# A change to a kernel

A Trainium2 kernel in raw Bass. Each change is traced through the code before it is run; then its result is given, and at the end why.

## The inputs

From the reference program:

~~~python
kernel_name = 'mk_audio_tower_d1_tok_audfeat512_r4_f85d8a'
~~~

The reference program's inputs, by name, type and shape:

~~~text
x: float32 [8, 375, 128]
L0_tok_W_z: float32 [128, 128, 2]
L0_tok_b_z: float32 [128]
L0_tok_W_f: float32 [128, 128, 2]
L0_tok_b_f: float32 [128]
L0_tok_W_o: float32 [128, 128, 2]
L0_tok_b_o: float32 [128]
L0_attn_pos_emb: float32 [511, 128]
L0_attn_ln_w: float32 [128]
L0_attn_ln_b: float32 [128]
L0_attn_Wq: float32 [128, 128]
L0_attn_bq: float32 [128]
L0_attn_Wk: float32 [128, 128]
L0_attn_bk: float32 [128]
L0_attn_Wv: float32 [128, 128]
L0_attn_bv: float32 [128]
L0_attn_Wo: float32 [128, 128]
L0_attn_bo: float32 [128]
L0_attn_Wp: float32 [128, 128]
L0_attn_pos_bias_u: float32 [128]
L0_attn_pos_bias_v: float32 [128]
L0_ffn_gate_w: float32 [128, 16]
L0_ffn_routing_bias: float32 [16]
L0_ffn_w1: float32 [16, 128, 1365]
L0_ffn_w2: float32 [16, 128, 1365]
L0_ffn_w3: float32 [16, 1365, 128]
L0_ffn_sw1: float32 [128, 1365]
L0_ffn_sw2: float32 [128, 1365]
L0_ffn_sw3: float32 [1365, 128]
~~~

## The kernel

This version passes the check below. Parts that the changes do not touch are left out, as marked.

~~~python
from contextlib import ExitStack
import numpy as np
import concourse.bass as bass
from concourse import mybir
F32 = mybir.dt.float32
F32R = mybir.dt.float32r
I32 = mybir.dt.int32
U32 = mybir.dt.uint32
ALU = mybir.AluOpType
ACT = mybir.ActivationFunctionType
AX = mybir.AxisListType
P = 128
B = 8
T_IN = 375
T = T_IN - 1
NT = 3
TP = NT * P
T_LAST = T - (NT - 1) * P
X_LAST = T_IN - (NT - 1) * P
D = 128
NH = 8
HD = D // NH
NPAIR = NH // 2
NPOS = 511
POSW = NPOS + 1
E = 16
TOPK = 4
F = 1365
FC = (F + P - 1) // P
F_LAST = F - (FC - 1) * P
EPS = 1e-5
UNITS = NH * NT
NTILES = B * NT
GT = 2 * P
ROUTED = (B * T * TOPK + E * (GT - 1)) // GT
ROUTED += ROUTED % 2
SHARED = NTILES * P // GT
READ, LOW = 4, 1
PAIRS = (FC + 1) // 2
ROW = D + 16
AT_W, AT_E, AT_ID = D, D + TOPK, D + 2 * TOPK
REGION = -(-(B * T + GT) // GT) * GT
ZERO_ROW = E * REGION
DUMP_ROW = ZERO_ROW + GT
XG_ROWS = DUMP_ROW + NT * P * TOPK
F_PAD = -(-F // 8) * 8
def parts_of(piece):
    if piece < 4:
        half = (F + 1) // 2
        return [(P, slice(0, half) if piece % 2 == 0 else slice(half, F))]
    half = (FC + 1) // 2 * D
    if piece == 4:
        return [(P, slice(0, half))]
    return [(P, slice(half, (FC - 1) * D)), (F_LAST, slice((FC - 1) * D, FC * D))]
class Steps:
    def __init__(self, engine, sem, alone=None):
        self.engine, self.sem, self.alone, self.base, self.n = engine, sem, alone, 0, 0
    def did(self, instruction):
        instruction.then_inc(self.sem, 1)
        self.n += 1
    def settle(self, alone=None):
        wait(self.engine, self.sem, self.base + self.n, alone or self.alone)
    def enter(self, i, per_turn):
        self.outer = self.base + self.n
        self.base, self.n = self.outer + i * per_turn, 0
    def leave(self, turns, per_turn):
        assert self.n == per_turn, (self.n, per_turn)
        self.base, self.n = self.outer + turns * per_turn, 0
def wait(engine, sem, value, alone=None):
    if not (isinstance(value, int) and value <= 0):
        engine.wait_ge(sem, value)
        if alone is not None and not isinstance(value, int):
            engine.sem_inc(alone, 1)
POS_TWICE = (10, 13, 16, 19)
POS_AT = {s: [s - 4 + sum(s > t for t in POS_TWICE) + i for i in range(2 if s in POS_TWICE else 1)] for s in range(4, 24)}
def side_jobs(prev, nxt):
    jobs = []
    if nxt:
        jobs += [(0, "q", 0), (1, "k", 0), (2, "v", 0), (3, "sqv", 0), (6, "sk", 0), (7, "squ", 0), (8, "sqv", 1),
                 (10, "sqv", 2), (11, "sk", 1), (13, "squ", 1), (16, "sqv", 3), (17, "sk", 2), (19, "squ", 2),
                 (24, "sk", 3), (25, "squ", 3)]
    if prev:
        jobs += [(4, "rt", 0), (5, "rb", 0), (9, "wo", 0), (12, "x2t", 0), (14, "gate", 0), (18, "count", 0)]
    return sorted(jobs, key=lambda j: j[0])
J_NEXT, J_PREV = len(side_jobs(False, True)), len(side_jobs(True, False))
J_FULL = J_NEXT + J_PREV
LOOP = B - 3
def jobs_before(b):
    if isinstance(b, int) and b <= 0:
        return J_NEXT * (b + 1)
    if isinstance(b, int) and b == B:
        return 2 * J_NEXT + (B - 2) * J_FULL + J_PREV
    return 2 * J_NEXT + (b - 1) * J_FULL
def build(nc, a, out):
    ctx = ExitStack()
    with ctx:
        address = {}
        def sb(name, shape, dt=F32):
            address[name] = -(-nc.sbuf_base // 32) * 32
            return ctx.enter_context(nc.sbuf_tensor(name, shape, dt))
        def sem(name):
            return ctx.enter_context(nc.semaphore(name))
        bank = [ctx.enter_context(nc.psum_tensor(f"bank{i}", [P, 512], F32)) for i in range(8)]
        pos_dram = nc.dram_tensor("pos_scores", (NH, TP * POSW), F32).ap()
        xg_dram = nc.dram_tensor("dispatched_x", (XG_ROWS, ROW), F32).ap()
        xs_dram = nc.dram_tensor("shared_x", (NTILES * P, D), F32).ap()
        sum_dram = nc.dram_tensor("token_sums", (NTILES * P + GT, D), F32).ap()
# ... lines 108 to 126 left out
        def early(shape):
            n = int(np.prod(shape[1:]))
            flat = arena[:, used[0]:used[0] + n]
            used[0] += n
            if len(shape) == 2:
                return flat
            return flat.rearrange("p (a b) -> p a b", a=shape[1])
# ... lines 134 to 145 left out
        HX = sb("HX", [P, B, TP])
# ... lines 147 to 195 left out
        before = sb("before", [P, NT + 1, E])
# ... lines 197 to 218 left out
        def over(host, floats, name, shape, dt=F32):
            return nc.alloc_sbuf_tensor_at(name, shape, dt, offset=address[host] + 4 * floats)
# ... lines 221 to 248 left out
        var_ready, rstd_ready = sem("var_ready"), sem("rstd_ready")
        n2_ready, n2_ps, hn_ready = sem("n2_ready"), sem("n2_ps"), sem("hn_ready")
        hx_ready, hx_done = sem("hx_ready"), sem("hx_done")
        misc_ps, misc_free = sem("misc_ps"), sem("misc_free")
# ... lines 253 to 280 left out
        def shifted(h, t):
            base = pos_dram[h:h + 1, 0:TP * POSW]
            return bass.AP(base.tensor, base.offset + T + t * P * NPOS, [[NPOS, P], [1, T]])
        block = ctx.enter_context(nc.Block())
        N_SMALL = 3 + 5 + 2 + 9 + 4
        @block.sync
        def _(sp):
# ... lines 288 to 302 left out
            def load_x(b):
                wait(sp, xT_ps, b)
                sp.dma_start(x_in[:, 0:NT - 1, :], a["x"][bass.ds(b, 1), 0:(NT - 1) * P, :].rearrange(
                    "o (t p) d -> p (o t) d", p=P)).then_inc(x_loaded, 16)
                sp.dma_start(x_in[0:X_LAST, NT - 1, :], a["x"][bass.ds(b, 1), (NT - 1) * P:T_IN, :].rearrange(
                    "o p d -> (o p) d")).then_inc(x_loaded, 16)
            load_x(0)
            with sp.Fori(1, B) as b:
                load_x(b)
            def write_pos(b, h):
                wait(sp, pos_sb, UNITS * b + NT * h + NT, sp_gate)
                wait(sp, pos_read[h % 4], 16 * NT * (2 * b - 1 + h // 4))
                sp.dma_start(pos_rows[:, h, :].rearrange("(t p) w -> p t w", p=P), pos_out[:, h % 2, :, :]).then_inc(
                    pos_written[h % 2], 16)
            def read_pos(b, h):
                wait(sp, scored, UNITS * b + NT * (h - 3))
                wait(sp, pos_written[h % 2], 16 * (4 * b + h // 2 + 1))
                for t in range(NT):
                    sp.dma_start(pos_in[:, h % 4, t, :], shifted(h, t)).then_inc(pos_read[h % 4], 16)
# ... lines 322 to 340 left out
            sp_body(0, True, False, True)
            with sp.Fori(1, 1 + LOOP) as b:
                sp_body(b, True, True, True)
            sp_body(B - 2, True, True, True)
            sp_body(B - 1, True, True, False)
            def load_weights(w, s, w1, w2, w3a, w3b):
                wait(sp, w1_lo_ready, 2 * (w - 1))
                sp.dma_start(raw1[s][:, :], w1).then_inc(w_loaded[s], 16)
                wait(sp, w23_lo_ready, 4 * (w - 2) + 2)
                sp.dma_start(raw2[s][:, :], w2).then_inc(w_loaded[s], 16)
                wait(sp, w23_lo_ready, 4 * (w - 1))
                sp.dma_start(raw3[s][:, 0:F3 - D].rearrange("p (c d) -> p c d", d=D), w3a).then_inc(w_loaded[s], 16)
                sp.dma_start(raw3[s][0:F_LAST, F3 - D:F3], w3b).then_inc(w_loaded[s], 16)
            def load_routed_weights(w, s):
                e = sp.value_load(table[0:1, 0, bass.ds(w - 1, 1)], min_val=0, max_val=E - 1)
                load_weights(w, s, a["ffn_w1"][bass.ds(e, 1), :, :].rearrange("o d f -> (o d) f"),
                             a["ffn_w2"][bass.ds(e, 1), :, :].rearrange("o d f -> (o d) f"),
                             a["ffn_w3"][bass.ds(e, 1), 0:(FC - 1) * P, :].rearrange("o (c p) d -> p (o c) d", p=P),
                             a["ffn_w3"][bass.ds(e, 1), (FC - 1) * P:F, :].rearrange("o p d -> (o p) d"))
            def load_shared_x(j, s):
                wait(sp, xe_ps, j - 1)
                sp.dma_start(xe[:, s, :, 0:D], xs_dram[bass.ds(j * GT, GT), :].rearrange("(t p) d -> p t d", p=P)).then_inc(xe_loaded[s], 16)
            def load_routed_x(r, s):
                wait(sp, xe_ps, r + SHARED - 1, sp_gate)
                wait(sp, rows_known, r - 1, sp_gate)
                row = sp.value_load(table[0:1, 1, bass.ds(r, 1)], min_val=0, max_val=ZERO_ROW)
                sp.dma_start(xe[:, s, :, :], xg_dram[bass.ds(row, GT), :].rearrange("(t p) d -> p t d", p=P)).then_inc(xe_loaded[s], 16)
            def store_y(j, s):
                sp.wait_ge(y_rows_ready, j + 1)
                sp.dma_start(sum_dram[bass.ds(j * GT, GT), :].rearrange("(t p) d -> p t d", p=P), y_rows[:, s, :, :]).then_inc(y_stored, 16)
# ... lines 371 to 386 left out
            sp.dma_start(xg_dram[ZERO_ROW:ZERO_ROW + GT, :].rearrange("(t p) d -> p t d", p=P), pad_rows[:, :, :]).then_inc(pads_written, 16)
            with sp.Fori(1, SHARED // 2 - 1) as i:
                for s in range(2):
                    load_shared_x(2 * i + s + 2, s)
                    store_y(2 * i + s - 1, 1 - s)
            sp.wait_ge(pads_written, 16 * (E + 1))
            for j in range(SHARED - 2, SHARED + 2):
                load_routed_weights(j - SHARED + 3, (j + 1) % 2)
                load_routed_x(j + 2 - SHARED, j % 2)
                if j <= SHARED:
                    store_y(j - 1, (j - 1) % 2)
            with sp.Fori(1, ROUTED // 2 - 1) as i:
                for s in range(2):
                    load_routed_weights(2 * i + s + 3, 1 - s)
# ... lines 401 to 406 left out
        def _(pool):
            g = nc.gpsimd
            step = Steps(pool, pool_step, pool_gate)
            def pw(sem_, value):
                wait(pool, sem_, value, pool_gate)
# ... lines 412 to 456 left out
            def inverse_root(n):
                pw(var_ready, n + 1)
                step.did(g.tensor_scalar_add(vareps[:], mv[:, :, 1], EPS))
                step.settle()
                g.tensor_tensor(rstd[:], vareps[:], minus_half[:], ALU.pow).then_inc(rstd_ready, 1)
            def pool_mixer(b):
                inverse_root(2 * b)
                inverse_root(2 * b + 1)
                pw(hx_ready, b + 1)
                g.tensor_tensor(HX[:, bass.ds(b, 1), :].rearrange("p o (t d) -> p (o t) d", d=D),
                                hx_part[:].rearrange("p (t d) -> p t d", d=D),
                                bo_row[:, :].unsqueeze(1).to_broadcast([P, NT, D]), ALU.add).then_inc(hx_done, 1)
            def split(sem_, n, t, hi, lo, w):
                pw(sem_, n)
                g.tensor_tensor(lo[:, 0:w], t[:, 0:w], hi[:, 0:w].bitcast(F32), ALU.subtract).then_inc(split_ready, 1)
            pw(weights_in, 16 * N_SMALL)
            split(t_ready, 1, t_k, hi_k, lo_k, 512)
            PER = 2
            with pool.Fori(0, B) as b:
                step.enter(b, PER)
                pool_mixer(b)
            step.leave(B, PER)
            def diag(b, h):
                pw(av_done, NH * (b - 1) + h + 1)
                g.tensor_copy(v_diag[:, :, h, h * HD:(h + 1) * HD], v_rows[:, :, h * HD:(h + 1) * HD]).then_inc(v_diag_ready, 1)
            def copy_hn(b):
                pw(misc_ps, jobs_before(b - 2) + 3) if not isinstance(b, int) or b >= 1 else None
                pw(hn_ready, b + 1)
                g.tensor_copy(hnb[:, :], hnT[:, bass.ds(b * TP, TP)]).then_inc(hnb_ready, 1)
            def split_low(w, s, piece):
                pw(w_hi_ready, 6 * w + piece + 1)
                raw, hi, lo = (raw2, hi2, lo2) if piece < 4 else (raw3, hi3, lo3)
                for rows, part in parts_of(piece):
                    ins = g.tensor_tensor(lo[s][0:rows, part], raw[s][0:rows, part], hi[s][0:rows, part].bitcast(F32), ALU.subtract)
                ins.then_inc(w23_lo_ready, 1)
# ... lines 492 to 505 left out
                heads = list(range(NH - 3 if att else NH)) if nxt else []
                if nxt:
                    pw(misc_free, jobs_before(b) + 3)
                for h in heads[:3]:
                    diag(b + 1, h)
                if not att and prev:
                    for piece in range(2, 6):
                        split_low(0, 0, piece)
                if prev:
                    pw(slot_ready, b)
                    g.tensor_copy(H2[:, bass.ds(b - 1, 1), :].rearrange("p o (t d) -> p (o t) d", d=D), h2[:, :, :]).then_inc(h2_kept, 1)
                    for t in range(NT):
                        for k in range(TOPK):
                            c = t * TOPK + k
                            pool.indirect_dma_start(xg_dram[:, :], bass.IndirectOffsetOnAxis(slot_i[:, c:c + 1], 0),
                                                    x2_row[:, t, :], None).then_inc(scattered, 16)
                for h in heads[3:]:
                    diag(b + 1, h)
            PER = 1
            copy_hn(0)
            pool_body(-1, False, False, True)
            pool_body(0, True, False, True)
            with pool.Fori(1, 1 + LOOP) as b:
                step.enter(b - 1, PER)
                pool_body(b, True, True, True)
            step.leave(LOOP, PER)
            pool_body(B - 2, True, True, True)
            pool_body(B - 1, True, True, False)
            pool_body(B, False, True, False)
            def add_rows(r, s):
                pw(y_rows_ready, SHARED + r + 1)
                pw(y_added, 32 * r)
                for t in range(2):
                    pool.indirect_dma_start(sum_dram[:, :], bass.IndirectOffsetOnAxis(row_id[:, s, t:t + 1], 0),
                                            y_rows[:, s, t, :], None, compute_op=ALU.add).then_inc(y_added, 16)
            def pool_tile(r, s, split, add):
                for piece in (2, 3):
                    if split:
                        split_low(r + 2, s, piece)
                if split:
                    split_low(r + 2, s, 4)
                if add:
                    add_rows(r - 1, 1 - s)
                if split:
                    split_low(r + 2, s, 5)
            for piece in range(2, 6):
                split_low(1, 1, piece)
            pool_tile(0, 0, True, False)
            pw(y_stored, 16 * SHARED)
            pw(zeroed, 16)
            pool_tile(1, 1, True, True)
            with pool.Fori(1, ROUTED // 2 - 1) as i:
                for s in range(2):
                    pool_tile(2 * i + s, s, True, True)
            pool_tile(ROUTED - 2, 0, True, True)
            pool_tile(ROUTED - 1, 1, False, True)
            add_rows(ROUTED - 1, 1)
        @block.tensor
        def _(pe):
            mm, tr = nc.tensor.matmul, nc.tensor.transpose
            pe.wait_ge(weights_in, 16 * N_SMALL)
            pe.wait_ge(consts_ready, 1)
            raws = [gate_raw[:, i, :].rearrange("h (d k) -> h k d", k=2)[:, k, :] for i in range(3) for k in range(2)]
            raws += [att_raw[:, i, :] for i in range(5)]
            for n, raw in enumerate(raws):
                ins = tr(bank[n // 4][:, (n % 4) * P:(n % 4 + 1) * P], raw, ident[:])
                if n % 4 == 3 or n == len(raws) - 1:
                    ins.then_inc(setup_ps, 1)
            for t in range(4):
                rows = P if t < 3 else NPOS - 3 * P
                ins = tr(bank[3][:, t * P:t * P + rows], pos_raw[0:rows, t, :], ident[0:rows, 0:rows])
            ins.then_inc(setup_ps, 1)
            pe.wait_ge(setup_sb, 5)
            mm(bank[4][:, :], wT[:, 10, :], posT[:, :], start=True, stop=True).then_inc(setup_ps, 1)
            pe.wait_ge(split_ready, 1)
            for j in range(NPAIR):
                wait(pe, setup_sb, 5 + j)
                mm(bank[5][:, :], spread_k_hi[:, j, :], hi_k[:, :], start=True, stop=False)
                mm(bank[5][:, :], spread_k_lo[:, j, :], lo_k[:, :], start=False, stop=True).then_inc(setup_ps, 1)
            def pe_mixer(b):
                pe.wait_ge(x_loaded, 32 * b + 32)
                for t in range(NT):
                    rows = P if t < NT - 1 else X_LAST
                    ins = tr(bank[0][:, t * P:t * P + rows], x_in[0:rows, t, :], ident[0:rows, 0:rows])
                ins.then_inc(xT_ps, 1)
                pe.wait_ge(xT_sb, b + 1)
                for i in range(3):
                    mm(bank[1 + i][:, 0:T], wT[:, 2 * i, :], xT[:, 0:T], start=True, stop=False)
                    mm(bank[1 + i][:, 0:T], wT[:, 2 * i + 1, :], xT[:, 1:T_IN], start=False, stop=True).then_inc(conv_ps, 1)
                pe.wait_ge(hT_ready, b + 1)
                for t in range(NT):
                    ins = tr(bank[4][:, t * P:(t + 1) * P], hT[:, t * P:(t + 1) * P], ident[:])
                ins.then_inc(h_ps, 1)
                pe.wait_ge(n2_ready, b + 1)
                for t in range(NT):
                    ins = tr(bank[5][:, t * P:(t + 1) * P], n2[:, t, :], ident[:])
                ins.then_inc(n2_ps, 1)
            pe.wait_ge(setup_sb, 9)
            with pe.Fori(0, B) as b:
                pe_mixer(b)
            pe.wait_ge(hn_ready, B)
            mi = bank[7]
            def side(b, pos_in_list, name, j):
                index = jobs_before(b) + pos_in_list
                wait(pe, misc_free, index)
                if name == "q":
                    pe.wait_ge(hnb_ready, b + 2)
                    ins = mm(mi[:, 0:TP], wT[:, 6, :], hnb[:, :], start=True, stop=True)
                elif name == "k":
                    ins = mm(mi[:, 0:TP], wT[:, 7, :], hnb[:, :], start=True, stop=True)
                elif name == "v":
                    for t in range(NT):
                        ins = mm(mi[:, t * P:(t + 1) * P], hnb[:, t * P:(t + 1) * P], wT[:, 8, :], start=True, stop=True)
                elif name in ("sqv", "squ", "sk"):
                    hi, lo, sh, sl = {"sqv": (hi_qv, lo_qv, spread_q_hi, spread_q_lo),
                                      "squ": (hi_qu, lo_qu, spread_q_hi, spread_q_lo),
                                      "sk": (hi_k, lo_k, spread_k_hi, spread_k_lo)}[name]
                    if j == 0:
                        pe.wait_ge(split_ready, 3 * b + {"sqv": 5, "squ": 6, "sk": 7}[name])
                    mm(mi[:, 0:TP], sh[:, j, :], hi[:, 0:TP], start=True, stop=False)
                    ins = mm(mi[:, 0:TP], sl[:, j, :], lo[:, 0:TP], start=False, stop=True)
                elif name == "rt":
                    pe.wait_ge(inv_ready, b)
                    for t in range(NT):
                        ins = tr(mi[0:NH, t * P:(t + 1) * P], inv_rowsum[:].rearrange("p (h t) -> p t h", t=NT)[:, t, :], ident[:])
                elif name == "rb":
                    ins = mm(mi[:, 0:TP], head_rows[:, :], inv_T[:, :], start=True, stop=True)
                elif name == "wo":
                    for t in range(NT):
                        ins = mm(mi[:, t * P:(t + 1) * P], oT[:, t * P:(t + 1) * P], wT[:, 9, :], start=True, stop=True)
                elif name == "x2t":
                    pe.wait_ge(x2_ready, b)
                    for t in range(NT):
                        ins = tr(mi[:, t * P:(t + 1) * P], x2[:, t, :], ident[:])
                elif name == "gate":
                    for t in range(NT):
                        ins = mm(mi[:, t * E:(t + 1) * E], x2T[:, t * P:(t + 1) * P], gate_w[:, :], start=True, stop=True)
                elif name == "count":
                    pe.wait_ge(chosen_ready, b)
                    flat = chosen[:, :, :].rearrange("p t e -> p (t e)")
                    mm(mi[:, 0:NT * E], tri[:, :], flat, start=True, stop=True)
                    ins = mm(mi[:, NT * E:2 * NT * E], ones[:, :], flat, start=True, stop=True)
                ins.then_inc(misc_ps, 1)
            def pe_body(b, att, prev, nxt):
                jobs = side_jobs(prev, nxt)
                where = {(name, j): i for i, (_, name, j) in enumerate(jobs)}
                started = not (isinstance(b, int) and b <= 0)
                for s in range(UNITS + 2):
                    u = UNITS * b + s
                    for i, (at, name, j) in enumerate(jobs):
                        if at == s:
                            side(b, i, name, j)
                    if (att and s < UNITS - 1) or (nxt and s == UNITS - 1):
                        h, t = (s + 1) // NT % NH, (s + 1) % NT
                        pair, half = h // 2, 64 * (h % 2)
                        wait(pe, scored, u)
                        if h % 2 == 0 and t == 0 and s == UNITS - 1:
                            pe.wait_ge(misc_free, jobs_before(b) + where["squ", 0] + 1)
                        elif pair == NPAIR - 1 and h % 2 == 0 and t == 0:
                            pe.wait_ge(misc_free, jobs_before(b))
                        mm(bank[(s + 1) % 2][:, 0:T], qu_stack[half:half + 64, pair, t * P:(t + 1) * P],
                           k_stack[half:half + 64, pair, 0:T], start=True, stop=True).then_inc(content_ps, 1)
                    if nxt:
                        for m in POS_AT.get(s, []):
                            h1, t1 = m // NT, m % NT
                            pair, half = h1 // 2, 64 * (h1 % 2)
                            if m % (2 * NT) == 0:
                                pe.wait_ge(misc_free, jobs_before(b) + where["sqv", pair] + 1)
                            wait(pe, pos_sb, UNITS * (b + 1) + m - 1)
                            mm(bank[2 + m % 2][:, :], qv_stack[half:half + 64, pair, t1 * P:(t1 + 1) * P],
                               p_stack[half:half + 64, pair, :], start=True, stop=True).then_inc(pos_ps, 1)
                    if (att and 1 <= s < UNITS) or (s == 0 and started):
                        wait(pe, probs_ready, u)
                        wait(pe, probsT_sb, u - 2)
                        for c in range(NT):
                            ins = tr(bank[4 + (s + 1) % 2][:, c * P:(c + 1) * P], probs[:, (s + 1) % 2, c * P:(c + 1) * P], ident[:])
                        ins.then_inc(probsT_ps, 1)
                    if (att and s >= 5 and s % NT == 2 and s < UNITS) or (s == 2 and started):
                        gh = NH * b + (s - 5) // NT
# ... lines 685 to 695 left out
            pe_body(0, True, False, True)
            with pe.Fori(1, 1 + LOOP) as b:
                pe_body(b, True, True, True)
            pe_body(B - 2, True, True, True)
            pe_body(B - 1, True, True, False)
            pe_body(B, False, True, False)
            def chunks(c):
                return [k for k in (2 * c, 2 * c + 1) if k < FC]
            def width(k):
                return P if k < FC - 1 else F_LAST
            def transposes(j, s, n):
                pe.wait_ge(xe_loaded[s], 16 * n)
                wait(pe, x_ready, j)
                for t in range(2):
                    ins = tr(bank[6][:, t * P:(t + 1) * P], xe[:, s, t, 0:D], ident[:])
                ins.then_inc(xe_ps, 1)
            def y_transposes(j, s):
                wait(pe, y_sb, j + 1)
                wait(pe, y_rows_ready, j)
                for t in range(2):
                    ins = tr(bank[7][:, t * P:(t + 1) * P], yT[:, s, t * P:(t + 1) * P], ident[:])
                ins.then_inc(yT_ps, 1)
            def up(s, c, first_bank, hi, lo, sem_):
                for i, k in enumerate(chunks(c)):
                    dst = bank[first_bank + c % 2][0:width(k), i * GT:(i + 1) * GT]
                    cols_ = slice(k * P, k * P + width(k))
                    mm(dst, hi[:, cols_], x_hi[:, s, :], start=True, stop=False)
                    mm(dst, hi[:, cols_], x_lo[:, s, :], start=False, stop=False)
                    ins = mm(dst, lo[:, cols_], x_hi[:, s, :], start=False, stop=True)
                ins.then_inc(sem_, 1)
            def down(j, s, ws, w, c):
                if c == 0:
                    wait(pe, y_sb, j - 1)
                    if w is not None:
                        wait(pe, w23_lo_ready, 4 * w + 3)
                if c == (FC + 1) // 4 and w is not None:
                    wait(pe, w23_lo_ready, 4 * w + 4)
                pe.wait_ge(g_lo_ready, PAIRS * j + c + 1)
                for i, k in enumerate(chunks(c)):
                    dst, rows = bank[4 + s][:, 0:GT], width(k)
                    wh, wl = hi3[ws][0:rows, k * D:(k + 1) * D], lo3[ws][0:rows, k * D:(k + 1) * D]
                    gh, gl = (x_[0:rows, c % 2, i * GT:(i + 1) * GT] for x_ in (g_hi, g_lo))
                    mm(dst, wh, gh, start=k == 0, stop=False)
                    mm(dst, wh, gl, start=False, stop=False)
                    ins = mm(dst, wl, gh, start=False, stop=k == FC - 1)
                ins.then_inc(down_ps, 1)
            def tile(j, s, ws, w, prev_ws, after):
                first = isinstance(j, int) and j == 0
                wait(pe, x_ready, j + 1)
                for c in range(PAIRS):
                    if w is not None and c == 0:
                        pe.wait_ge(w1_lo_ready, 2 * w + 2)
                    wait(pe, silu_ready, PAIRS * j + c - 1)
                    up(s, c, 0, hi1[ws], lo1[ws], a_ps)
                    if w is not None and c == 0:
                        pe.wait_ge(w23_lo_ready, 4 * w + 2)
                    wait(pe, product_ready, PAIRS * j + c - 1)
                    up(s, c, 2, hi2[ws], lo2[ws], b_ps)
                    if c >= 2:
                        down(j, s, ws, w, c - 2)
                    elif not first:
                        down(j - 1, 1 - s, prev_ws, None, PAIRS - 2 + c)
                    if c == 1 and after is not None:
                        transposes(j + 1, 1 - s, after)
                    if c == 3 and not first:
                        y_transposes(j - 1, 1 - s)
            pe.wait_ge(scored, UNITS * B)
            pe.wait_ge(pos_sb, UNITS * B)
            pe.wait_ge(probsT_sb, UNITS * B)
            pe.wait_ge(oT_copied, B)
            pe.wait_ge(misc_free, jobs_before(B))
            transposes(0, 0, 1)
            tile(0, 0, 0, 0, 0, 1)
            tile(1, 1, 0, None, 0, 2)
            with pe.Fori(1, SHARED // 2) as i:
                for s in range(2):
                    tile(2 * i + s, s, 0, None, 0, i + 1 + s)
            tile(SHARED, 0, 1, 1, 0, SHARED // 2 + 1)
            tile(SHARED + 1, 1, 0, 2, 1, SHARED // 2 + 2)
            HALF = (SHARED + ROUTED) // 2
            with pe.Fori(SHARED // 2 + 1, HALF - 1) as i:
                for s in range(2):
                    tile(2 * i + s, s, 1 - s, 2 * i + s - SHARED + 1, s, i + 1 + s)
            tile(2 * HALF - 2, 0, 1, ROUTED - 1, 0, HALF)
            tile(2 * HALF - 1, 1, 0, ROUTED, 1, None)
            down(2 * HALF - 1, 1, 0, None, PAIRS - 2)
            down(2 * HALF - 1, 1, 0, None, PAIRS - 1)
            y_transposes(2 * HALF - 1, 1)
        @block.scalar
        def _(act):
            f = nc.scalar.activation
            step = Steps(act, act_step)
            pe_ready = setup_ps
            for n in range(3):
                act.wait_ge(pe_ready, n + 1)
                w = 4 if n < 2 else 3
                nc.scalar.copy(wT[:, 4 * n:4 * n + w, :].rearrange("p a b -> p (a b)"), bank[n][:, 0:w * P]).then_inc(setup_sb, 1)
            act.wait_ge(pe_ready, 4)
            act.wait_ge(consts_ready, 1)
            nc.scalar.copy(posT[:, 0:NPOS], bank[3][:, 0:NPOS]).then_inc(setup_sb, 1)
            act.wait_ge(weights_in, 16 * N_SMALL)
            step.did(nc.scalar.mul(qbias[:, :], cols[:, 5:7], -0.25))
            step.did(nc.scalar.mul(fz[:, 0:1], cols[:, 3:4], -0.25))
            step.settle()
            f(qbias[:, :], qbias[:, :], ACT.Identity, bias=fz[:, 0:1]).then_inc(setup_sb, 1)
            act.wait_ge(pe_ready, 5)
            nc.scalar.copy(hi_k[:, :], bank[4][:, :])
            nc.scalar.copy(t_k[:, :], bank[4][:, :]).then_inc(t_ready, 1)
            for j in range(NPAIR):
                act.wait_ge(pe_ready, 6 + j)
                nc.scalar.copy(p_stack[:, j, :], bank[5][:, :]).then_inc(setup_sb, 1)
            def act_mixer(b):
                act.wait_ge(xT_ps, b + 1)
                nc.scalar.copy(xT[:, 0:T_IN], bank[0][:, 0:T_IN]).then_inc(xT_sb, 1)
                for i, fn in enumerate((ACT.Tanh, ACT.Sigmoid, ACT.Sigmoid)):
                    act.wait_ge(conv_ps, 3 * b + i + 1)
                    if i == 0:
                        wait(act, hT_ready, b)
                    f(gates[:, i, :], bank[1 + i][:, 0:T], fn, bias=cols[:, i:i + 1]).then_inc(conv_sb, 1)
                act.wait_ge(n2_ps, b + 1)
                f(hnT[:, bass.ds(b * TP, TP)], bank[5][:, 0:TP], ACT.Identity, bias=cols[:, 8:9],
                  scale=cols[:, 7:8]).then_inc(hn_ready, 1)
            act_mixer(0)
            with act.Fori(1, B) as b:
                act_mixer(b)
            mi = bank[7]
            def act_side(b, i, name, j):
                n = jobs_before(b) + i
                if name == "q":
                    act.wait_ge(misc_ps, n + 1)
                    wait(act, split_ready, 3 * b + 4)
                    f(hi_qv[:, :], mi[:, 0:TP], ACT.Identity, bias=qbias[:, 1:2], scale=-0.25)
                    f(t_qv[:, :], mi[:, 0:TP], ACT.Identity, bias=qbias[:, 1:2], scale=-0.25).then_inc(t_ready, 1)
                    f(hi_qu[:, :], mi[:, 0:TP], ACT.Identity, bias=qbias[:, 0:1], scale=-0.25)
                    f(t_qu[:, :], mi[:, 0:TP], ACT.Identity, bias=qbias[:, 0:1], scale=-0.25).then_inc(misc_free, 1)
                elif name == "k":
                    act.wait_ge(misc_ps, n + 1)
                    f(hi_k[:, 0:TP], mi[:, 0:TP], ACT.Identity, bias=cols[:, 4:5])
                    f(t_k[:, 0:TP], mi[:, 0:TP], ACT.Identity, bias=cols[:, 4:5]).then_inc(misc_free, 1)
                elif name in ("sqv", "squ", "sk"):
                    act.wait_ge(misc_ps, n + 1)
                    dst = {"sqv": qv_stack, "squ": qu_stack, "sk": k_stack}[name]
                    nc.scalar.copy(dst[:, j, :], mi[:, 0:TP]).then_inc(misc_free, 1)
                elif name == "x2t":
                    act.wait_ge(misc_ps, n + 1)
                    nc.scalar.copy(x2T[:, :], mi[:, 0:TP]).then_inc(misc_free, 1)
            def act_body(b, att, prev, nxt):
                jobs = side_jobs(prev, nxt)
                for s in range(UNITS + 2):
                    u = UNITS * b + s
                    if nxt:
                        for m in POS_AT.get(s - 1, []):
                            h1, t1 = m // NT, m % NT
                            act.wait_ge(pos_ps, UNITS * (b + 1) + m + 1)
                            if t1 == 0:
                                wait(act, pos_written[h1 % 2], 16 * (4 * (b + 1) + h1 // 2))
                            nc.scalar.copy(pos_out[:, h1 % 2, t1, 1:POSW], bank[2 + m % 2][:, 0:NPOS]).then_inc(pos_sb, 1)
                    for i, (at, name, j) in enumerate(jobs):
                        if at == s:
                            act_side(b, i, name, j)
                    if att and s < UNITS:
                        act.wait_ge(scored, u + 1)
                        wait(act, probsT_ps, u - 1)
                        if s == 0:
                            wait(act, inv_ready, b)
                        f(probs[:, s % 2, 0:T], score[:, s % 2, :], ACT.Exp, bias=least[:, s % 2:s % 2 + 1], scale=-1.0,
                          accum_out=rowsum[:, s:s + 1]).then_inc(probs_ready, 1)
                    if s == 3 and prev:
                        act.wait_ge(av_done, NH * b)
                        nc.scalar.copy(oT_raw[:, :], bank[6][:, 0:TP]).then_inc(oT_copied, 1)
                    if s == 16 and prev:
                        act.wait_ge(shift_ready, b)
                        f(exp_v[:, :, :], shifted_v[:, :, :], ACT.Exp).then_inc(exp_ready, 1)
            act_body(-1, False, False, True)
            act_body(0, True, False, True)
            with act.Fori(1, 1 + LOOP) as b:
                act_body(b, True, True, True)
            act_body(B - 2, True, True, True)
            act_body(B - 1, True, True, False)
            act_body(B, False, True, False)
            def split_high(w, s, piece, loads):
                if piece == 0:
                    act.wait_ge(w_loaded[s], 64 * loads)
                raw, hi = ((raw1, hi1), (raw2, hi2), (raw3, hi3))[piece // 2]
                for rows, part in parts_of(piece):
                    ins = nc.scalar.copy(hi[s][0:rows, part], raw[s][0:rows, part])
                ins.then_inc(w_hi_ready, 1)
            def g_high(j, s, c):
                act.wait_ge(product_ready, PAIRS * j + c + 1)
                wait(act, down_ps, PAIRS * j + c - 1)
                rows, w = (P, 2 * GT) if 2 * c + 1 < FC else (F_LAST, GT)
                nc.scalar.copy(g_hi[0:rows, c % 2, 0:w], product[0:rows, c % 2, 0:w]).then_inc(g_hi_ready, 1)
            def x_high(j, s):
                act.wait_ge(xe_ps, j + 1)
                wait(act, b_ps, PAIRS * (j - 1))
                nc.scalar.copy(x_hi[:, s, :], bank[6][:, 0:GT]).then_inc(x_hi_ready, 1)
            def copy_yT(j, s):
                act.wait_ge(down_ps, PAIRS * (j + 1))
                wait(act, yT_ps, j - 1)
                nc.scalar.copy(yT[:, s, :], bank[4 + s][:, 0:GT]).then_inc(y_sb, 1)
            def act_tile(j, s, split, loads, nxt):
                first = isinstance(j, int) and j == 0
                for c in range(PAIRS):
                    rows, w = (P, 2 * GT) if 2 * c + 1 < FC else (F_LAST, GT)
                    act.wait_ge(a_ps, PAIRS * j + c + 1)
                    wait(act, product_ready, PAIRS * j + c - 1)
                    f(act_a[0:rows, c % 2, 0:w], bank[c % 2][0:rows, 0:w], ACT.Silu).then_inc(silu_ready, 1)
                    if c > 0:
                        g_high(j, s, c - 1)
                    elif not first:
                        g_high(j - 1, 1 - s, PAIRS - 1)
                    if c == 2 and not first:
                        copy_yT(j - 1, 1 - s)
                    if c == 2 and nxt:
                        x_high(j + 1, 1 - s)
                    if split is not None:
                        split_high(split, s, c, loads)
            for i in range(2):
                act.wait_ge(pos_written[i], 16 * NH * B // 2)
            for piece in range(6):
                split_high(0, 0, piece, 1)
            x_high(0, 0)
            act_tile(0, 0, None, None, True)
            act_tile(1, 1, None, None, True)
            with act.Fori(1, SHARED // 2 - 1) as i:
                for s in range(2):
                    act_tile(2 * i + s, s, None, None, True)
            act_tile(SHARED - 2, 0, None, None, True)
            act_tile(SHARED - 1, 1, 1, 1, True)
            HALF = (SHARED + ROUTED) // 2
            with act.Fori(SHARED // 2, HALF - 1) as i:
                for s in range(2):
                    act_tile(2 * i + s, s, 2 * i + s - SHARED + 2, i - SHARED // 2 + 2, True)
            act_tile(2 * HALF - 2, 0, ROUTED, ROUTED // 2 + 1, True)
            act_tile(2 * HALF - 1, 1, None, None, False)
            g_high(2 * HALF - 1, 1, PAIRS - 1)
            copy_yT(2 * HALF - 1, 1)
        @block.vector
        def _(dve):
            v = nc.vector
            step = Steps(dve, dve_step)
            def norm_stats(srcs):
                for t, src in enumerate(srcs):
                    step.did(v.bn_stats(stats[:, t, :], src))
                step.settle(dve_gate)
                for t in range(NT):
                    ins = v.bn_aggr(mv[:, t, :], stats[:, t, :])
                    if t == NT - 1:
                        ins.then_inc(var_ready, 1)
            def normalise(dst, srcs, n, sem_):
                dve.wait_ge(rstd_ready, n + 1)
                for t, src in enumerate(srcs):
                    ins = v.tensor_scalar(dst[:, t, :], src, mv[:, t, 0:1], rstd[:, t:t + 1], ALU.subtract, ALU.mult)
                    if sem_ is None:
                        step.did(ins)
                if sem_ is not None:
                    ins.then_inc(sem_, 1)
            def dve_mixer(b):
                dve.wait_ge(conv_sb, 3 * b + 2)
                step.did(v.scalar_tensor_tensor(out=fz[:, :], in0=gates[:, 1, :], scalar=1.0, in1=gates[:, 0, :],
                                                op0=ALU.subtract, op1=ALU.mult))
                step.settle()
                step.did(v.tensor_tensor_scan(cell[:, :], gates[:, 1, :], fz[:, :], 0.0, ALU.mult, ALU.subtract))
                step.settle()
                dve.wait_ge(conv_sb, 3 * b + 3)
                v.tensor_tensor(hT[:, 0:T], cell[:, :], gates[:, 2, :], ALU.mult).then_inc(hT_ready, 1)
                dve.wait_ge(h_ps, b + 1)
                h_rows = [bank[4][:, t * P:(t + 1) * P] for t in range(NT)]
                x1_rows = [x1[:, t, :] for t in range(NT)]
                norm_stats(h_rows)
                normalise(x1, h_rows, 2 * b, None)
                step.settle()
                norm_stats(x1_rows)
                wait(dve, hx_done, b)
                v.tensor_tensor(hx_part[:, :], bank[4][:, 0:TP], x1[:, :, :].rearrange("p t d -> p (t d)"), ALU.add).then_inc(hx_ready, 1)
                wait(dve, n2_ps, b)
                normalise(n2, x1_rows, 2 * b + 1, n2_ready)
            dve.wait_ge(consts_ready, 1)
            dve.wait_ge(setup_sb, 9)
            PER = 2 + 3 + 3 + 3
            with dve.Fori(0, B) as b:
                step.enter(b, PER)
                dve_mixer(b)
            step.leave(B, PER)
            mi = bank[7]
            def dve_side(b, i, name, part):
                n = jobs_before(b) + i
                if name not in ("v", "rt", "rb", "wo", "gate", "count"):
                    return
                if part == 0:
                    dve.wait_ge(misc_ps, n + 1)
                if (name, part) == ("v", 0):
                    wait(dve, v_diag_ready, NH * (b + 1))
                    v.tensor_tensor(v_rows[:, :, :], mi[:, 0:TP].rearrange("p (t d) -> p t d", t=NT),
                                    bv_row[:, :].unsqueeze(1).to_broadcast([P, NT, D]), ALU.add).then_inc(misc_free, 1)
                elif (name, part) == ("rt", 0):
                    v.tensor_copy(inv_T[:, :], mi[0:NH, 0:TP]).then_inc(misc_free, 1)
                elif (name, part) == ("rb", 0):
                    dve.wait_ge(oT_copied, b)
                    v.tensor_tensor(oT[:, :], oT_raw[:, :], mi[:, 0:TP], ALU.mult).then_inc(misc_free, 1)
                elif (name, part) == ("wo", 0):
                    wait(dve, h2_kept, b - 1)
                    wait(dve, x2_stored, 16 * (b - 1))
                    wait(dve, scattered, 16 * NT * TOPK * (b - 1))
                    v.tensor_tensor(h2[:, :, :].rearrange("p t d -> p (t d)"), mi[:, 0:TP],
                                    HX[:, bass.ds(b - 1, 1), :].rearrange("p o d -> p (o d)"), ALU.add).then_inc(misc_free, 1)
                    dve.wait_ge(misc_free, n + 1)
                    norm_stats([h2[:, t, :] for t in range(NT)])
                elif (name, part) == ("wo", 1):
                    normalise(x2, [h2[:, t, :] for t in range(NT)], 2 * B + b - 1, x2_ready)
                elif (name, part) == ("gate", 0):
                    v.tensor_tensor(logits[:, :, :], mi[:, 0:NT * E].rearrange("p (t e) -> p t e", t=NT),
                                    rb_row[:, :].unsqueeze(1).to_broadcast([P, NT, E]), ALU.add).then_inc(misc_free, 1)
                    wait(dve, misc_free, n + 1, dve_gate)
                    for t in range(NT):
                        step.did(v.max(top_v[:, t, :], logits[:, t, :]))
                    step.settle(dve_gate)
                    for t in range(NT):
                        step.did(v.max_index(top_i[:, t, :], top_v[:, t, :], logits[:, t, :]))
                elif (name, part) == ("gate", 1):
                    step.settle()
                    wait(dve, exp_ready, b - 1)
                    v.tensor_tensor(shifted_v[:, :, :], top_v[:, :, 0:TOPK], top_v[:, :, 0:1].to_broadcast([P, NT, TOPK]),
                                    ALU.subtract).then_inc(shift_ready, 1)
                    step.did(v.tensor_copy(top_f[:, :, :], top_i[:, :, 0:TOPK]))
                    step.settle()
                    ranks = top_f[:, :, :].rearrange("p t k -> p (t k)")
                    step.did(v.tensor_tensor(onehot[:, :, :], ranks.unsqueeze(2).to_broadcast([P, NT * TOPK, E]),
                                             iota_e[:, :].unsqueeze(1).to_broadcast([P, NT * TOPK, E]), ALU.is_equal))
                elif (name, part) == ("gate", 2):
                    step.settle()
                    step.did(v.tensor_tensor(onehot[:, :, :], onehot[:, :, :],
                                             valid[:, :].unsqueeze(2).to_broadcast([P, NT * TOPK, E]), ALU.mult))
                    step.settle()
                    v.tensor_reduce(chosen[:, :, :], onehot[:, :, :].rearrange("p (t k) e -> p t e k", t=NT), AX.X,
                                    ALU.add).then_inc(chosen_ready, 1)
                elif (name, part) == ("count", 0):
                    for t in range(NT):
                        step.did(v.tensor_tensor(before[:, t + 1, :], before[:, t, :], mi[:, (NT + t) * E:(NT + t + 1) * E], ALU.add))
                        step.settle()
                    step.did(v.tensor_tensor(place[:, :, :], before[:, 0:NT, :], mi[:, 0:NT * E].rearrange("p (t e) -> p t e", t=NT), ALU.add))
                    step.settle()
                    v.tensor_copy(before[:, 0, :], before[:, NT, :]).then_inc(misc_free, 1)
                elif (name, part) == ("count", 1):
                    dve.wait_ge(misc_free, n + 1)
                    step.did(v.tensor_tensor(place[:, :, :], place[:, :, :], region_e[:, :].unsqueeze(1).to_broadcast([P, NT, E]), ALU.add))
                    step.settle()
                    step.did(v.tensor_tensor(picked[:, :, :].rearrange("p (t k) e -> p t k e", t=NT),
                                             onehot[:, :, :].rearrange("p (t k) e -> p t k e", t=NT),
                                             place[:, :, :].unsqueeze(2).to_broadcast([P, NT, TOPK, E]), ALU.mult))
                    step.settle()
                    step.did(v.tensor_reduce(slot_f[:, :], picked[:, :, :], AX.X, ALU.add))
                elif (name, part) == ("count", 2):
                    step.settle()
                    step.did(v.tensor_tensor(slot_f[:, :], slot_f[:, :], dump_rows[:, :], ALU.add))
                    dve.wait_ge(exp_ready, b)
                    step.did(v.tensor_reduce(exp_sum[:, :], exp_v[:, :, :], AX.X, ALU.add))
                    step.settle()
                    step.did(v.reciprocal(exp_sum[:, :], exp_sum[:, :]))
                    step.did(v.tensor_copy(x2_row[:, :, AT_E:AT_E + TOPK], top_f[:, :, :]))
                    step.did(v.tensor_copy(x2_row[:, :, AT_ID:AT_ID + 1], ids_f[:, :].unsqueeze(2)))
                    step.did(v.tensor_scalar(ids_f[:, :], ids_f[:, :], float(TP), None, ALU.add))
                    step.settle()
# ... lines 1059 to 1090 left out
            dve_body(0, True, False, True)
            with dve.Fori(1, 1 + LOOP) as b:
                step.enter(b - 1, DVE_PER_BATCH)
                dve_body(b, True, True, True)
            step.leave(LOOP, DVE_PER_BATCH)
            dve_body(B - 2, True, True, True)
            dve_body(B - 1, True, True, False)
            dve_body(B, False, True, False)
            def split_low(w, s, piece):
                dve.wait_ge(w_hi_ready, 6 * w + piece + 1)
                for rows, part in parts_of(piece):
                    v.tensor_tensor(lo1[s][:, part], raw1[s][:, part], hi1[s][:, part].bitcast(F32), ALU.subtract).then_inc(w1_lo_ready, 1)
            def x_low(j, s):
                dve.wait_ge(x_hi_ready, j + 1)
                v.tensor_tensor(x_lo[:, s, :], bank[6][:, 0:GT], x_hi[:, s, :].bitcast(F32), ALU.subtract).then_inc(x_ready, 1)
# ... lines 1106 to 1109 left out
            def chain(ins):
                step.did(ins)
                step.settle()
# ... lines 1113 to 1137 left out
            def g_low(j, s, c):
                dve.wait_ge(g_hi_ready, PAIRS * j + c + 1)
                rows, w = (P, 2 * GT) if 2 * c + 1 < FC else (F_LAST, GT)
                v.tensor_tensor(g_lo[0:rows, c % 2, 0:w], product[0:rows, c % 2, 0:w], g_hi[0:rows, c % 2, 0:w].bitcast(F32),
                                ALU.subtract).then_inc(g_lo_ready, 1)
            def read_rows(r, s):
                dve.wait_ge(x_ready, SHARED + r + 1)
                wait(dve, y_added, 32 * (r - 1))
                v.tensor_copy(tile_expert[:, :], tile_e[:, bass.ds(r, 1)]).then_inc(expert_ready, 1)
                dve.wait_ge(expert_ready, r + 1)
                for t in range(2):
                    v.tensor_copy(row_id[:, s, t:t + 1], xe[:, s, t, AT_ID:AT_ID + 1])
                for t in range(2):
                    ins = v.scalar_tensor_tensor(out=same[:, t, :], in0=xe[:, s, t, AT_E:AT_E + TOPK], scalar=tile_expert[:, 0:1],
                                                 in1=xe[:, s, t, AT_W:AT_W + TOPK], op0=ALU.is_equal, op1=ALU.mult,
                                                 accum_out=row_weight[:, s, t:t + 1])
                ins.then_inc(rows_known, 1)
            def shared_rows(j, s):
                wait(dve, y_stored, 16 * (j - 1))
                dve.wait_ge(yT_ps, j + 1)
                v.tensor_tensor(y_rows[:, s, :, :].rearrange("p t d -> p (t d)"), bank[7][:, 0:GT],
                                H2_flat[:, bass.ds(j * GT, GT)], ALU.add).then_inc(y_rows_ready, 1)
            def routed_rows(j, s):
                wait(dve, y_added, 32 * (j - SHARED - 1))
                wait(dve, rows_known, j - SHARED + 1)
                dve.wait_ge(yT_ps, j + 1)
                for t in range(2):
                    ins = v.tensor_scalar(y_rows[:, s, t, :], bank[7][:, t * P:(t + 1) * P], row_weight[:, s, t:t + 1], None, ALU.mult)
                ins.then_inc(y_rows_ready, 1)
# ... lines 1167 to 1189 left out
            dve_tile(1, 1, None, False, shared_rows, True)
            with dve.Fori(1, SHARED // 2 - 1) as i:
                for s in range(2):
                    dve_tile(2 * i + s, s, None, False, shared_rows, True)
# ... lines 1194 to 1197 left out
            HALF = (SHARED + ROUTED) // 2
            with dve.Fori(SHARED // 2 + 1, HALF - 1) as i:
                for s in range(2):
                    dve_tile(2 * i + s, s, 2 * i + s - SHARED + 2, True, routed_rows, True)
# ... lines 1202 to 1205 left out
DVE_PER_BATCH = 26
def kernel(**inputs):
    import concourse.bacc as bacc
    from concourse.bass_utils import run_bass_kernel_spmd as run
    nc = bacc.Bacc("TRN2", target_bir_lowering=False, num_devices=1)
    arrays, aps = {}, {}
    for name, value in inputs.items():
# ... lines 1213 to 1215 left out
        aps[short] = nc.dram_tensor(f"in_{short}", v.shape, mybir.dt.from_np(v.dtype), kind="ExternalInput").ap()
    out = nc.dram_tensor("out", (B, T, D), F32, kind="ExternalOutput").ap()
# ... lines 1218 to 1221 left out
~~~

## The check

Each version is built for the chip and then run in the instruction-level simulator with its race detector on. The run must end, and the outputs must be finite and agree with the reference within bounds. A version can fail by a data race, a semaphore race, a deadlock, NaN or inf, wrong values, a read of memory that it has not written, or a refusal by the build. The simulator fills memory that was never written with NaN and refuses most reads of bytes that still belong to an earlier tile. The race detector takes semaphore waits and drains, with what follows from them, as order. Queue order serves between TensorE's matmuls and transposes, except in the row-tile case below; on another engine it does not order a compute instruction's write after an earlier compute instruction's read, whatever the distance. It also counts as data races, when nothing orders them, two engines on one PSUM bank and 32-partition quadrant, reads included; two matmuls from different row tiles of one tiling mode into one bank and quadrant; and two Pool instructions in which different Q7 cores both read or both write the same 16 partitions, the cores being counted from each operand's start partition. A wait on an engine's compute instruction covers its earlier compute instructions. Most reads of SBUF or PSUM bytes last written under another tensor's name are refused, padding included.

## Change 1, to the kernel above

~~~diff
--- before.py
+++ after.py
@@ -582,7 +582,7 @@
                 wait(pe, setup_sb, 5 + j)
                 mm(bank[5][:, :], spread_k_hi[:, j, :], hi_k[:, :], start=True, stop=False)
                 mm(bank[5][:, :], spread_k_lo[:, j, :], lo_k[:, :], start=False, stop=True).then_inc(setup_ps, 1)
-            def pe_mixer(b):
+            def pe_gates(b):
                 pe.wait_ge(x_loaded, 32 * b + 32)
                 for t in range(NT):
                     rows = P if t < NT - 1 else X_LAST
@@ -592,17 +592,24 @@
                 for i in range(3):
                     mm(bank[1 + i][:, 0:T], wT[:, 2 * i, :], xT[:, 0:T], start=True, stop=False)
                     mm(bank[1 + i][:, 0:T], wT[:, 2 * i + 1, :], xT[:, 1:T_IN], start=False, stop=True).then_inc(conv_ps, 1)
+            def pe_h(b):
                 pe.wait_ge(hT_ready, b + 1)
                 for t in range(NT):
                     ins = tr(bank[4][:, t * P:(t + 1) * P], hT[:, t * P:(t + 1) * P], ident[:])
                 ins.then_inc(h_ps, 1)
+            def pe_n2(b):
                 pe.wait_ge(n2_ready, b + 1)
                 for t in range(NT):
                     ins = tr(bank[5][:, t * P:(t + 1) * P], n2[:, t, :], ident[:])
                 ins.then_inc(n2_ps, 1)
             pe.wait_ge(setup_sb, 9)
-            with pe.Fori(0, B) as b:
-                pe_mixer(b)
+            pe_gates(0)
+            with pe.Fori(0, B - 1) as b:
+                pe_h(b)
+                pe_gates(b + 1)
+                pe_n2(b)
+            pe_h(B - 1)
+            pe_n2(B - 1)
             pe.wait_ge(hn_ready, B)
             mi = bank[7]
             def side(b, pos_in_list, name, j):
@@ -804,7 +811,7 @@
             for j in range(NPAIR):
                 act.wait_ge(pe_ready, 6 + j)
                 nc.scalar.copy(p_stack[:, j, :], bank[5][:, :]).then_inc(setup_sb, 1)
-            def act_mixer(b):
+            def act_gates(b):
                 act.wait_ge(xT_ps, b + 1)
                 nc.scalar.copy(xT[:, 0:T_IN], bank[0][:, 0:T_IN]).then_inc(xT_sb, 1)
                 for i, fn in enumerate((ACT.Tanh, ACT.Sigmoid, ACT.Sigmoid)):
@@ -812,12 +819,15 @@
                     if i == 0:
                         wait(act, hT_ready, b)
                     f(gates[:, i, :], bank[1 + i][:, 0:T], fn, bias=cols[:, i:i + 1]).then_inc(conv_sb, 1)
+            def act_hn(b):
                 act.wait_ge(n2_ps, b + 1)
                 f(hnT[:, bass.ds(b * TP, TP)], bank[5][:, 0:TP], ACT.Identity, bias=cols[:, 8:9],
                   scale=cols[:, 7:8]).then_inc(hn_ready, 1)
-            act_mixer(0)
-            with act.Fori(1, B) as b:
-                act_mixer(b)
+            act_gates(0)
+            with act.Fori(0, B - 1) as b:
+                act_gates(b + 1)
+                act_hn(b)
+            act_hn(B - 1)
             mi = bank[7]
             def act_side(b, i, name, j):
                 n = jobs_before(b) + i
@@ -950,7 +960,7 @@
                         step.did(ins)
                 if sem_ is not None:
                     ins.then_inc(sem_, 1)
-            def dve_mixer(b):
+            def dve_scan(b):
                 dve.wait_ge(conv_sb, 3 * b + 2)
                 step.did(v.scalar_tensor_tensor(out=fz[:, :], in0=gates[:, 1, :], scalar=1.0, in1=gates[:, 0, :],
                                                 op0=ALU.subtract, op1=ALU.mult))
@@ -959,6 +969,7 @@
                 step.settle()
                 dve.wait_ge(conv_sb, 3 * b + 3)
                 v.tensor_tensor(hT[:, 0:T], cell[:, :], gates[:, 2, :], ALU.mult).then_inc(hT_ready, 1)
+            def dve_norms(b):
                 dve.wait_ge(h_ps, b + 1)
                 h_rows = [bank[4][:, t * P:(t + 1) * P] for t in range(NT)]
                 x1_rows = [x1[:, t, :] for t in range(NT)]
@@ -972,11 +983,14 @@
                 normalise(n2, x1_rows, 2 * b + 1, n2_ready)
             dve.wait_ge(consts_ready, 1)
             dve.wait_ge(setup_sb, 9)
+            dve_scan(0)
             PER = 2 + 3 + 3 + 3
-            with dve.Fori(0, B) as b:
+            with dve.Fori(0, B - 1) as b:
                 step.enter(b, PER)
-                dve_mixer(b)
-            step.leave(B, PER)
+                dve_norms(b)
+                dve_scan(b + 1)
+            step.leave(B - 1, PER)
+            dve_norms(B - 1)
             mi = bank[7]
             def dve_side(b, i, name, part):
                 n = jobs_before(b) + i
~~~

### Trace

**Step 1. The diff, hunk by hunk.**
- Hunk 1: `pe_mixer` becomes `pe_gates` (bank[0], bank[1..3], `x_loaded`, `xT_ps`, `xT_sb`, `conv_ps`).
- Hunk 2: `pe_h` (bank[4], hT, `h_ps`) and `pe_n2` (bank[5], n2, `n2_ps`) are split off. PE order is now gates(0); for b=0..6: h(b), gates(b+1), n2(b); then h(7), n2(7).
- Hunks 3 and 4: `act_mixer` splits into `act_gates` (xT, gates, `conv_sb`) and `act_hn` (bank[5] to hnT, `hn_ready`). ACT order is gates(0); for b=0..6: gates(b+1), hn(b); then hn(7).
- Hunks 5 to 7: `dve_mixer` splits into `dve_scan` and `dve_norms`. DVE order is scan(0); for b=0..6: norms(b), scan(b+1); then norms(7). The `step` base shifts.

**Step 2. Step counts on DVE.** `dve_scan` has 2 `did` calls and `dve_norms` has 3+3+3=9.
- scan(0) leaves base 0, n=2, and its settles wait for 1 and 2.
- `enter` sets outer=2 and base=2+11i. Trip 0 starts at 2, trip 3 at 35, trip 6 at 68.
- Each trip adds 9+2=11=`PER`, so the assertion in `leave` holds and base becomes 2+77=79.
- norms(7) adds 9, giving 88, the same total as 8·11 before. A later `enter` takes base+n=88.

The counts agree.

**Step 3. Can the engines wait in a cycle?** First trip:
- PE h(0) needs `hT_ready` 1, from scan(0), which needs `conv_sb` 3 from act_gates(0). Nothing there needs a later item.
- PE gates(1) needs `x_loaded` 64; the load waits for `xT_ps` 1, already given. It then needs `xT_sb` 2 from act_gates(1), which ACT reaches directly after gates(0).
- act_gates(1) waits for `hT_ready` 1, given by scan(0).
- norms(0) needs `h_ps` 1 and Pool's `rstd_ready` 1 and 2, then gives `n2_ready` 1. PE n2(0) gives `n2_ps` 1, and act_hn(0) follows.

A middle trip, b=3, repeats this with `hT_ready` 4, `xT_sb` 5 and `n2_ready` 4. At the end h(7) needs `hT_ready` 8 from scan(7), and n2(7) needs `n2_ready` 8. No cycle appears.

**Step 4. Banks 0 to 3 and xT.** Does gates(b+1) on PE overwrite bank[0] while ACT still copies it? PE passed `pe.wait_ge(xT_sb, b + 1)` inside gates(b), so that copy is done. Banks 1 to 3 are read by ACT up to `conv_sb` 3b+3. PE h(b) waits for `hT_ready` b+1, and DVE incremented that only after `dve.wait_ge(conv_sb, 3 * b + 3)`. For xT, ACT rewrites it after `xT_ps` b+2, whose transposes follow the conv matmuls of b on PE, and a wait on an engine's compute instruction covers its earlier compute instructions. All three are ordered.

**Step 5. gates, fz, cell and hT.** act_gates(b+1) waits for `hT_ready` b+1, after every DVE read of gates for b. scan(b+1) comes after norms(b), which opens with `dve.wait_ge(h_ps, b + 1)`. PE's h(b) waited for the last instruction of scan(b), so the reads of cell and hT by then are complete. fz's reader was settled. No fault here.

**Step 6. bank[4], mv, x1 and n2.** PE h(b+1) writes bank[4] after `hT_ready` b+2, given by scan(b+1), which DVE issues after norms(b) with its `hx_part` read. That wait covers those reads. Does norms(b+1) rewrite mv or x1 while the n2 normalise of b still reads? It waits for `h_ps` b+2; PE h(b+1) stands after n2(b), which waited for `n2_ready` b+1. The normalise has therefore finished. rstd is rewritten by Pool after `var_ready` 2b+3, again later than those reads. n2 itself is guarded by `wait(dve, n2_ps, b)`.

**Step 7. bank[5].** PE n2(b+1) writes it, and act_hn(b) reads it with `bank[5][:, 0:TP]`. What orders that read before that write? Formerly ACT ran hn(b) before the gates of b+1, so any `conv_sb` increment of b+1 covered hn(b), and it reached PE through `hT_ready`. Now hn(b) follows gates(b+1), so `conv_sb` 3(b+1)+3 does not cover it.

Inside the loop another path exists. Before n2(1), PE executes gates(2), which waits for `xT_sb` 3. That increment comes from the copy in act_gates(2), after act_hn(0) on ACT, so the read is covered. For b=3: n2(4) follows gates(5), `xT_sb` 6, after act_hn(3). For n2(6), gates(7) waits for `xT_sb` 8, in act_gates(7), after act_hn(5). These are closed.

The last pair is different. After the loop stand only:

`pe_h(B - 1)`
`pe_n2(B - 1)`

There is no gates(8). The write of n2(7) into bank[5] must follow act_hn(6), which ACT issues after act_gates(7).

**Step 8. Is there any indirect order for n2(7) against act_hn(6)?** PE's waits after n2(6) are `hT_ready` 8 and `n2_ready` 8.
- `hT_ready` 8 comes from scan(7), which waits for `conv_sb` 23 and 24. Those are increments of act_gates(7), issued before act_hn(6).
- `n2_ready` 8 comes from norms(7): `h_ps` 8 (PE), `rstd_ready` 15 and 16 (Pool), `hx_done` 7 (Pool), `n2_ps` 7 (PE), and own settles.
- Pool's `pool_mixer` waits only on `var_ready` and `hx_ready`, both DVE.

act_hn(6) increments only `hn_ready`, and PE's wait on it, `pe.wait_ge(hn_ready, B)`, comes after n2(7). Among these printed lines nothing links act_hn(6) to n2(7).

The accesses overlap fully: TensorE writes columns 0 to 383 of bank[5] on all 128 partitions, and ScalarE reads the same columns. The Trainium skill's PSUM page says two engines on one bank and quadrant do not get arbitrated, so a semaphore must order them. In practice act_hn(6) starts at `n2_ps` 7 and would likely finish during the norms of batch 7, so values may come out right. The detector goes by order, and there is none.

**Step 9. Remaining places.** After the mixer PE waits for `hn_ready` 8, which covers all ACT reads. norms(7)'s bank[4] reads precede `n2_ready` 8. Operands and memory are unchanged, so legality and space do not shift. The left-out lines of `dve_body`, `pe_body` and `sp_body` come after the mixers on their engines and cannot add a wait between the instructions of step 8.

**Step 10. Forecast.** Counts, liveness and the other buffers hold. The loop trips are kept in order by `xT_sb` from the next gates, but the peeled tail lacks that wait, so act_hn(B-2)'s read of bank[5] and pe_n2(B-1)'s transposes into it are unordered on every schedule. The version is expected to be reported as a data race on a PSUM bank.

Verdict before the run: it fails with a data race (chance of passing: 5 in 100).

### Result

The version failed with a data race.

~~~text
PsumBankConflict: PSUM bank conflict (core 0): PE WRITE(bank5) and the earlier Activation READ(bank5) both use PSUM bank 5, partitions 0-31, and nothing orders them: the earlier instruction is Activation instruction #52 and engine PE is only synchronized with Activation instructions through #51.
Prior Instruction I-4807 : ACT Activation out=[dt.float32@hnT_set:R[Activation_tmp_4805][[3072, 128], [1, 384]]] in=[dt.float32@bank5_set:[[512, 128], [1, 384]], dt.float32@cols_set+8:[[9, 128], [1, 1]], dt.float32@cols_set+7:[[9, 128], [1, 1]], 0] func=ActivationFunctionType.Identity  update:S[hn_ready]++1
Current Instruction I-1751 :  PE Matmult wait:S[n2_ready]>=8 out=[dt.float32@bank5_set:[[512, 128], [1, 128]]] in=[dt.float32@ident_set:[[128, 128], [1, 128]], dt.float32@n2_set:[[384, 128], [1, 128]]] start_tensor_calc=True stop_tensor_calc=True is_transpose=True tile_size=(128, 128) tile_position=(0, 0) 
~~~

## Trying a fix

Steps 7 and 8 found this fault. ACT #52 (I-4807) is the `hnT` activation of act_hn(6), #51 the last gate activation of act_gates(7), and I-1751, waiting for `n2_ready` >= 8, opens pe_n2(7). The peeled tail needs PE to wait for `hn_ready` 7.

~~~diff
--- before.py
+++ after.py
@@ -610,4 +610,5 @@
                 pe_n2(b)
             pe_h(B - 1)
+            pe.wait_ge(hn_ready, B - 1)
             pe_n2(B - 1)
             pe.wait_ge(hn_ready, B)
~~~

The seventh `hn_ready` increment belongs to act_hn(6), so the wait orders its read of bank[5] before pe_n2(7) writes. It needs only `n2_ps` 7, given by pe_n2(6), so no cycle forms. The eighth increment needs `n2_ps` 8 and thus follows the wait. Earlier pairs stay covered by `xT_sb`. No space or step count changes. The remaining risk is a later fault, in left-out lines or in the peeled DVE norms, that the first report hid. Chance of passing: 92 in 100.

The patched version passed the check.

The run confirms that the missing order was the fault and that no second one was hidden; the patched version was not run on a chip. The patch cures it and gives up only a start of `pe_n2(7)` before act_hn(6) ends. "It needs only `n2_ps` 7" is false: act_hn(6) follows act_gates(7), which waits for `xT_ps` 8, `conv_ps` 24 and `hT_ready` 7. PE and DVE have given all of these by then, so no cycle forms. No other printed place needs mending.

## Why change 1 failed

Accesses by two engines to the same PSUM bank and quadrant must be ordered, reads included; here the earlier batch's read must come before the next batch's write. In the passing kernel `act_mixer` read `bank[5]` before the next batch's gates, so a later `conv_sb` wait covered that read.

The order is missing in the program itself. The Trainium skill's PSUM page says the chip raises an error on such an overlap, and colliding reads mostly get wrong data. Whether these two would overlap on a chip is not run.

The trace in hindsight. Steps 7 and 8 decided it, and both hold in their conclusion: the loop's pairs are closed and the tail's pair is open.

One slip is in step 8: "Pool's `pool_mixer` waits only on `var_ready` and `hx_ready`". `inverse_root` also has `step.settle()` on `pool_step`, Pool's own semaphore, so the conclusion stands.

The first result settles that no indirect order covers act_hn(6), and the patched version's pass shows that the one added wait supplies it. That the read would "likely finish" in time is a guess no run tests. Step 9 names left-out lines but places them after the mixers, so nothing rests on them.

To carry over. When a loop is software-pipelined and its tail peeled, check for each buffer whether its reuse was ordered only by a wait in the stage the tail drops. Check too whether moving a reader behind another stage's increments takes it out of their cover.
